# A change to a kernel

A Trainium2 kernel in raw Bass. Each change is traced through the code before it is run; then its result is given, and at the end why.

## The kernel

This version passes the check below. Parts that the changes do not touch are left out, as marked.

~~~python
import math
from contextlib import ExitStack
import concourse.bass as bass
from concourse import mybir
F32 = mybir.dt.float32
BF16 = mybir.dt.bfloat16
I32 = mybir.dt.int32
U32 = mybir.dt.uint32
U16 = mybir.dt.uint16
F32R = mybir.dt.float32r
ALU = mybir.AluOpType
ACT = mybir.ActivationFunctionType
AX = mybir.AxisListType
P = 125
D = 256
KC = D // 128
HEADS = 8
# ... lines 18 to 20 left out
ds = bass.ds
# ... lines 22 to 26 left out
        engines = (self.nc.sync, self.nc.scalar, self.nc.vector, self.nc.tensor, self.nc.gpsimd)
        for i, sem in enumerate(self.sems):
# ... lines 29 to 36 left out
    def sb(self, name, shape, dt=F32):
        return self.ctx.enter_context(self.nc.sbuf_tensor(f"{self.stage}_{name}", shape, dt))
# ... lines 39 to 51 left out
    def sem(self, name):
        self.sems.append(self.nc.alloc_semaphore(f"{self.stage}_{name}"))
        return self.sems[-1]
# ... lines 55 to 57 left out
def seen(count):
    return count + 1
class Chain:
    def __init__(self, eng, sem):
        self.eng, self.sem, self.base, self.n = eng, sem, 0, 0
# ... lines 63 to 94 left out
def wait_apart(eng, sem, value, passed):
    eng.wait_ge(sem, value)
    eng.sem_inc(passed, 1)
def split_high(dve, high, whole):
    return dve.tensor_copy(high.bitcast(F32R), whole)
def split_rest(dve, rest, whole, high):
    return dve.tensor_tensor(rest.bitcast(F32R), whole, high, ALU.subtract)
# ... lines 102 to 108 left out
def prepare(nc, io, dram, keep, NT):
    with ExitStack() as ctx:
# ... lines 111 to 143 left out
        def _(sp):
# ... lines 145 to 161 left out
            sp.dma_start(dram["edge_rows"][E:E + 512, :], dram["node_rows"][0:512, :]).then_inc(stored, 16)
# ... lines 163 to 172 left out
        def _(dve):
# ... lines 174 to 185 left out
            with dve.Fori(0, NT, 1) as t:
# ... lines 187 to 191 left out
            with dve.Fori(0, NT, 1) as t:
# ... lines 193 to 197 left out
            with dve.Fori(0, NT // 2, 1) as g:
# ... lines 199 to 205 left out
        def _(pe):
            pe.wait_ge(ident_ready, seen(1))
            pe.wait_ge(w_ready, seen(KC))
            with pe.Fori(0, NT // 2, 1) as g:
                for b in range(2):
                    pe.wait_ge(xn_copied[b], seen(g + 1))
                    pe.wait_ge(xnT_ready[b], seen(g))
                    for kc in range(KC):
                        last = pe.transpose(ps_t[b][:, kc, :], xn_tile[:, b, kc * 128:(kc + 1) * 128],
                                            keep["ident"][0:P, 0:P])
                    last.then_inc(xnT_in_psum[b], 1)
                for b in range(2):
                    pe.wait_ge(xnT_ready[b], seen(g + 1))
                    pe.wait_ge(xh_ready[b], seen(g))
                    for kc in range(KC):
                        last = pe.matmul(ps_h[b][:, 0:D + 2 * HEADS], xnT[:, b, kc, :], w[:, kc, :],
                                         start=(kc == 0), stop=(kc == KC - 1))
                    last.then_inc(xh_in_psum[b], 1)
        @block.scalar
        def _(act):
            with act.Fori(0, NT // 2, 1) as g:
                for b in range(2):
                    act.wait_ge(xn_ready, seen(2 * g + b + 1))
                    act.wait_ge(xnT_in_psum[b], seen(g))
                    act.activation(xn_tile[:, b, :], x_all[:, ds(2 * g + b, 1), :], ACT.Copy).then_inc(xn_copied[b], 1)
                for b in range(2):
                    act.wait_ge(xnT_in_psum[b], seen(g + 1))
                    act.wait_ge(xh_in_psum[b], seen(g))
                    act.activation(xnT[:, b], ps_t[b][:], ACT.Copy).then_inc(xnT_ready[b], 1)
class Group:
    def __init__(self, i, j, k, layer, n_groups):
        self.i = i
        self.b = k % 2
        count = lambda k: layer * (n_groups // 2 + (k % 2 == 0) * (n_groups % 2)) + (k // 2) + j
        self.m = count(k)
def pipeline(eng, layer, n_groups, steps):
    depth = max(lag for lag, _ in steps)
    def turn(k, j):
        for lag, f in steps:
            g = k - lag
            if isinstance(j, int) and not 0 <= g < n_groups:
                continue
            f(Group(g + 2 * j, j, g, layer, n_groups))
    pairs = (n_groups - depth) // 2
    for k in range(depth):
        turn(k, 0)
    with eng.Fori(0, pairs, 1) as j:
        turn(depth, j)
        turn(depth + 1, j)
    for k in range(depth + 2 * pairs, n_groups + depth):
        turn(k, 0)
def mix(nc, io, dram, keep, NT):
    N = io["x"].shape[0]
    L, _, FF = io["L0_mix_W1"].shape
    NG = NT // 2
    T2 = 2 * P
    FC = FF // 128
    SCALE = float(DH) ** -0.25
    uses = (NG // 2 + NG % 2, NG // 2)
    E_LOCAL = dram["src"].shape[1]
    with ExitStack() as ctx:
        k = Kit(nc, ctx, "mix")
        X = k.sb("X", [P, NT, D])
        at_w1 = 4 * (NT * D - 4 * KC * FF - 2 * FC * T2)
        (big, w1, w2, hL), (w1_high, w1_rest, w2_high, w2_rest, uT_high, uT_rest, hT_rest) = k.share(
            [("big", [128, NT, D]), ("w1", [128, KC, FF]), ("w2", [128, FC, D]), ("hL", [128, 2, KC, T2])],
            [("w1_high", [128, KC, FF]), ("w1_rest", [128, KC, FF]), ("w2_high", [128, FC, D]), ("w2_rest", [128, FC, D]),
             ("uT_high", [128, 2, FC, T2]), (None, at_w1), ("uT_rest", [128, 2, FC, T2]), (None, 4 * (4 * KC * FF // 2 - 2 * FC * T2)),
             ("hT_rest", [128, 2, KC, T2])])
        kT_all = big[:].rearrange("p t d -> p (t d)")[:, 0:KC * N].rearrange("p (k n) -> p k n", k=KC)
        extra = big[0:P]
        wq, wk, wv, wo = (k.sb(n, [128, KC, D]) for n in ("wq", "wk", "wv", "wo"))
        ln = k.sb("ln", [128, 4, KC])
        bo, b2 = k.sb("bo", [128, 1, D]), k.sb("b2", [P, 1, D])
        b1 = k.sb("b1", [128, FC])
        stats = k.sb("stats", [P, NT, 6])
        mean, var = k.sb("mean", [P, NT, 1]), k.sb("var", [P, NT])
        rstd = k.sb("rstd", [P, NT, 1])
        rtmp = k.sb("rtmp", [P, 2, NT])
        xhat = k.sb("xhat", [P, 2, 2, D])
        hT = k.sb("hT", [128, 2, KC, T2])
        kexp = k.sb("kexp", [128, 2, KC, T2])
        kt = k.sb("kt", [P, 2, 2, D])
        vt = k.sb("vt", [P, 2, 2, D])
        kmaxs, ksums = k.sb("kmaxs", [128, KC, NG]), k.sb("ksums", [128, KC, NG])
# ... lines 291 to 297 stand in the diff
        wm = k.sb("wm", [128, KC, D])
        qmax = k.sb("qmax", [P, 2 * HEADS])
        qsum, qrec = k.sb("qsum", [P, 2 * HEADS]), k.sb("qrec", [P, 2 * HEADS])
        qs = kt
        qe = vt
        qT = kexp
        hT_high = k.sb("hT_high", [128, 2, KC, T2])
        u_raw = kexp
        ps = [k.ps(f"ps{i}", [128, 512]) for i in range(8)]
        def tok(bank):
            return bank[0:P, :].rearrange("p (t d) -> p t d", t=2)
        def feat(bank):
            return bank[:, 0:KC * T2].rearrange("p (k n) -> p k n", k=KC)
        pair = lambda name: [k.sem(f"{name}{b}") for b in range(2)]
        x_loaded = k.sem("x_loaded")
        wa_loaded, wb_loaded = k.sem("wa_loaded"), k.sem("wb_loaded")
        dve_done, stats0_done = k.sem("dve_done"), k.sem("stats0_done")
        res1_done, res2_done = k.sem("res1_done"), k.sem("res2_done")
        q_max_taken, q_summed, q_inverted = pair("q_max_taken"), pair("q_summed"), pair("q_inverted")
        const_ready = k.sem("const_ready")
        xhat_ready, xT_in_psum, hT_ready, h_stored = pair("xhat_ready"), pair("xT_in_psum"), pair("hT_ready"), pair("h_stored")
        k_in_psum, kmax_taken, k_copied = pair("k_in_psum"), pair("kmax_taken"), pair("k_copied")
        kbias_ready = k.sem("kbias_ready")
        h_loaded, kexp_ready, kx_in_psum, k_ready = pair("h_loaded"), pair("kexp_ready"), pair("kx_in_psum"), pair("k_ready")
        v_in_psum, v_ready, ctx_done = pair("v_in_psum"), pair("v_ready"), pair("ctx_done")
        ctx_ready, wm_in_psum, wm_ready = k.sem("ctx_ready"), k.sem("wm_in_psum"), k.sem("wm_ready")
        h_loaded2, q_in_psum, q_shifted, q_exped, q_ready = (pair(n) for n in ("h_loaded2_", "q_in_psum", "q_shifted", "q_exped", "q_ready"))
        qT_in_psum, qT_ready, attn_in_psum, attn_taken = pair("qT_in_psum"), pair("qT_ready"), pair("attn_in_psum"), pair("attn_taken")
        xhat2_ready, x1T_in_psum, h2T_ready = pair("xhat2_ready"), pair("x1T_in_psum"), pair("h2T_ready")
        up_in_psum, gelu_done = ([k.sem(f"{n}{f}") for f in range(FC // 2)] for n in ("up_in_psum", "gelu_done"))
        down_in_psum, down_taken = pair("down_in_psum"), pair("down_taken")
        bias_added = k.sem("bias_added")
        w_high_done, w_split = k.sem("w_high_done"), k.sem("w_split")
        h_high_done, h_split = pair("h_high_done"), pair("h_split")
        u_high_done, u_split = ([k.sem(f"{n}{f}") for f in range(FC // 2)] for n in ("u_high_done", "u_split"))
        mix_stored = k.sem("mix_stored")
# ... lines 334 to 344 stand in the diff
        @block.sync
        def _(sp):
            sp.dma_start(ie[:], dram["src"]).then_inc(src_loaded, 16)
            sp.dma_start(X[:], dram["res"][0].rearrange("(t p) d -> p t d", p=P)).then_inc(x_loaded, 16)
            def load_first(l):
                for tile, name in ((wk, "Wk"), (wv, "Wv"), (wq, "Wq"), (wo, "Wo")):
                    sp.dma_start(tile[:], io[f"L0_mix_{name}"][ds(l, 1)].rearrange("l (k p) n -> p (l k) n", p=128)).then_inc(wa_loaded, 16)
                for i, name in enumerate(("ln1_g", "ln1_b")):
                    sp.dma_start(ln[:, i, :], io[f"L0_mix_{name}"][ds(l, 1)].rearrange("l (k p) -> p (l k)", p=128),
                                 allow_slow_non_contiguous=True).then_inc(wa_loaded, 16)
                sp.dma_start(bo[:], io["L0_mix_bo"][ds(l, 1)][None].broadcast_to([128, 1, D])).then_inc(wa_loaded, 16)
            def load_feed(l):
                for i, name in enumerate(("ln2_g", "ln2_b")):
                    sp.dma_start(ln[:, 2 + i, :], io[f"L0_mix_{name}"][ds(l, 1)].rearrange("l (k p) -> p (l k)", p=128),
                                 allow_slow_non_contiguous=True).then_inc(wb_loaded, 16)
                sp.dma_start(w1[:], io["L0_mix_W1"][ds(l, 1)].rearrange("l (k p) n -> p (l k) n", p=128)).then_inc(wb_loaded, 16)
                sp.dma_start(w2[:], io["L0_mix_W2"][ds(l, 1)].rearrange("l (k p) n -> p (l k) n", p=128)).then_inc(wb_loaded, 16)
                sp.dma_start(b2[:], io["L0_mix_b2"][ds(l, 1)][None].broadcast_to([P, 1, D])).then_inc(wb_loaded, 16)
                sp.dma_start(b1[:], io["L0_mix_b1"][ds(l, 1)].rearrange("l (k p) -> p (l k)", p=128),
                             allow_slow_non_contiguous=True).then_inc(wb_loaded, 16)
            def layer(l):
                wait_apart(sp, res2_done, seen(l * (NG * 2)), passed_sp)
                load_feed(l)
                def store_h(g):
                    wait_apart(sp, hT_ready[g.b], seen(g.m + 1), passed_sp)
                    sp.dma_start(dram["hT"][ds(g.i, 1)].rearrange("g p k n -> p (g k) n"), hT[:, g.b]).then_inc(h_stored[g.b], 16)
                pipeline(sp, l, NG, [(0, store_h)])
                for b in range(2):
                    wait_apart(sp, h_stored[b], seen((l + 1) * (16 * uses[b])), passed_sp)
                def load_h(g):
                    wait_apart(sp, v_in_psum[g.b], seen(g.m), passed_sp)
                    wait_apart(sp, q_in_psum[g.b], seen(l * uses[g.b]), passed_sp)
                    sp.dma_start(hL[:, g.b], dram["hT"][ds(g.i, 1)].rearrange("g p k n -> p (g k) n")).then_inc(h_loaded[g.b], 16)
                pipeline(sp, l, NG, [(0, load_h)])
                def load_h2(g):
                    wait_apart(sp, q_in_psum[g.b], seen(g.m), passed_sp)
                    wait_apart(sp, v_in_psum[g.b], seen((l + 1) * uses[g.b]), passed_sp)
                    sp.dma_start(hL[:, g.b], dram["hT"][ds(g.i, 1)].rearrange("g p k n -> p (g k) n")).then_inc(h_loaded2[g.b], 16)
                pipeline(sp, l, NG, [(0, load_h2)])
            load_first(0)
            with sp.Fori(0, L - 1, 1) as l:
                layer(l)
                for b in range(2):
                    wait_apart(sp, q_in_psum[b], seen((l + 1) * uses[b]), passed_sp)
                wait_apart(sp, wm_ready, seen(l + 1), passed_sp)
                load_first(l + 1)
            layer(L - 1)
            sp.wait_ge(kbias_ready, seen(L))
            for b in range(2):
                sp.wait_ge(kexp_ready[b], seen(L * uses[b]))
                sp.wait_ge(down_in_psum[b], seen(L * uses[b]))
            sp.dma_start(extra, dram["x_plus_xn"].rearrange("(t p) d -> p t d", p=P)).then_inc(x_loaded, 16)
            sp.wait_ge(out_ready, seen(1))
            sp.dma_start(dram["mix_out"].rearrange("(t p) d -> p t d", p=P), X[:]).then_inc(mix_stored, 16)
            sp.wait_ge(mix_stored, seen(16))
        @block.gpsimd
        def _(pool):
            pool.memset(zeros[:], 0.0).then_inc(const_ready, 1)
            pool.memset(same_head[:], 1.0).then_inc(const_ready, 1)
            pool.wait_ge(const_ready, seen(2))
            pool.affine_select(out=same_head[:], in_=same_head[:], compare_op=ALU.is_ge, fill=0.0,
                               base=0, pattern=[[-DH, 4], [0, DH]], channel_multiplier=1).then_inc(const_ready, 1)
            pool.wait_ge(const_ready, seen(3))
            pool.affine_select(out=same_head[:], in_=same_head[:], compare_op=ALU.is_ge, fill=0.0,
                               base=DH - 1, pattern=[[DH, 4], [0, DH]], channel_multiplier=-1).then_inc(const_ready, 1)
# ... lines 410 to 456 stand in the diff
                pool.wait_ge(got_stored[b], (turns + (b < rest)) * 16)
            pool.wait_ge(got_a_stored, (turns + (rest > 0)) * 16)
        def layer_norm_stats(dve, chain, g):
            for t in range(2):
                chain.step(dve.bn_stats(stats[:, ds(2 * g.i + t, 1), :], X[:, ds(2 * g.i + t, 1), :]))
        @block.vector
        def _(dve):
            dve.wait_ge(x_loaded, seen(16))
            stats0 = Chain(dve, stats0_done)
            def first_stats(g):
                stats0.at(g.i * 2)
                layer_norm_stats(dve, stats0, g)
            pipeline(dve, 0, NG, [(0, first_stats)])
            dve.wait_ge(stats0_done, seen(2 * NG))
            chain = Chain(dve, dve_done)
            per_layer = 2 * (AGGREGATE_STEPS + RSQRT_STEPS) + 6
            with dve.Fori(0, L, 1) as l:
                chain.at(dve.snap(l * per_layer))
                dve.wait_ge(res2_done, seen(l * (2 * NG)))
                aggregate_stats(dve, chain, mean[:, :, 0], var[:], stats, D)
                rsqrt_eps(dve, chain, rstd[:, :, 0], var[:], (rtmp[:, 0, :], rtmp[:, 1, :]))
                def norm(ready, done):
                    def f(g):
                        dve.wait_ge(done[g.b], seen(g.m))
                        for t in range(2):
                            last = dve.tensor_scalar(xhat[:, g.b, t:t + 1, :], X[:, ds(2 * g.i + t, 1), :], mean[:, ds(2 * g.i + t, 1), 0],
                                                     rstd[:, ds(2 * g.i + t, 1), 0], ALU.subtract, ALU.mult)
                        last.then_inc(ready[g.b], 1)
                    return f
                def key_max(g):
                    dve.wait_ge(k_copied[g.b], seen(g.m + 1))
                    dve.tensor_reduce(kmaxs[:, :, ds(g.i, 1)], kT_all[:, :, ds(g.i * T2, T2)], AX.X, ALU.max).then_inc(kmax_taken[g.b], 1)
                for b in range(2):
                    dve.wait_ge(x1T_in_psum[b], seen(l * uses[b]))
                pipeline(dve, l, NG, [(0, norm(xhat_ready, xT_in_psum)), (2, key_max)])
                for b in range(2):
                    dve.wait_ge(kmax_taken[b], seen((l + 1) * uses[b]))
                chain.link(dve.tensor_reduce(kmax[:], kmaxs[:], AX.X, ALU.max))
                dve.tensor_scalar(kbias[:], kmax[:], -SCALE, None, ALU.mult).then_inc(kbias_ready, 1)
                def take_k(g):
                    dve.wait_ge(kx_in_psum[g.b], seen(g.m + 1))
                    dve.wait_ge(ctx_done[g.b], seen(g.m))
                    dve.tensor_copy(kt[:, g.b], tok(ps[g.b])).then_inc(k_ready[g.b], 1)
                for b in range(2):
                    wait_apart(dve, q_exped[b], seen(l * uses[b]), passed_dve)
                pipeline(dve, l, NG, [(0, take_k)])
                for b in range(2):
                    dve.wait_ge(ctx_done[b], seen((l + 1) * uses[b]))
                for kc in range(KC):
                    last = dve.tensor_tensor(ctxT[:, kc, :], ps[4][:, kc * 128:(kc + 1) * 128],
                                             same_head[:].rearrange("p a b -> p (a b)"), ALU.mult)
                last.then_inc(ctx_ready, 1)
                chain.link(dve.tensor_reduce(ksum[:], ksums[:], AX.X, ALU.add))
                chain.link(dve.reciprocal(krec[:], ksum[:]))
                dve.wait_ge(wm_in_psum, seen(l + 1))
                for kc in range(KC):
                    chain.step(dve.tensor_scalar(wm[:, kc, :], ps[5][:, kc * D:(kc + 1) * D], krec[:, kc:kc + 1], None, ALU.mult))
                dve.wait_ge(wa_loaded, seen((l + 1) * (16 * 7)))
                chain.link(dve.tensor_scalar(bo[:], bo[:], 1.0 / HEADS, None, ALU.mult))
                dve.tensor_tensor(wm[:], wm[:], bo[:].broadcast_to([128, KC, D]), ALU.add).then_inc(wm_ready, 1)
                def per_head(ap):
                    return ap.rearrange("p t (h e) -> p (t h) e", e=DH)
                def largest(g):
                    dve.wait_ge(q_in_psum[g.b], seen(g.m + 1))
                    dve.tensor_reduce(qmax[:], per_head(tok(ps[g.b])), AX.X, ALU.max).then_inc(q_max_taken[g.b], 1)
                def shift(g):
                    dve.wait_ge(q_max_taken[g.b], seen(g.m + 1))
                    dve.wait_ge(q_exped[g.b], seen(g.m))
                    dve.tensor_tensor(per_head(qs[:, g.b]), per_head(tok(ps[g.b])), qmax[:, :, None].broadcast_to([P, 2 * HEADS, DH]),
                                      ALU.subtract).then_inc(q_shifted[g.b], 1)
                def total(g):
                    dve.wait_ge(q_exped[g.b], seen(g.m + 1))
                    dve.tensor_reduce(qsum[:], per_head(qe[:, g.b]), AX.X, ALU.add).then_inc(q_summed[g.b], 1)
                def invert(g):
                    dve.wait_ge(q_summed[g.b], seen(g.m + 1))
                    dve.reciprocal(qrec[:], qsum[:]).then_inc(q_inverted[g.b], 1)
                def normalise(g):
                    dve.wait_ge(q_inverted[g.b], seen(g.m + 1))
                    dve.tensor_tensor(per_head(qe[:, g.b]), per_head(qe[:, g.b]), qrec[:, :, None].broadcast_to([P, 2 * HEADS, DH]),
                                      ALU.mult).then_inc(q_ready[g.b], 1)
                def residual(banks, ready, taken, bias, sem):
                    def f(g):
# ... lines 539 to 543 left out
                        if bias is None:
                            wait_apart(dve, taken[g.b], seen(g.m + 1), passed_dve)
                        else:
                            dve.wait_ge(taken[g.b], seen(g.m + 1))
                            dve.tensor_tensor(rows, rows, bias[:].broadcast_to([P, 2, D]), ALU.add).then_inc(bias_added, 1)
                            wait_apart(dve, bias_added, seen(l * NG + g.i + 1), passed_dve)
# ... lines 550 to 560 left out
                for i, (rest, whole, high) in enumerate(((w1_rest, w1, w1_high), (w2_rest, w2, w2_high))):
                    dve.wait_ge(w_high_done, seen(2 * l + i + 1))
                    split_rest(dve, rest[:], whole[:], high[:]).then_inc(w_split, 1)
# ... lines 564 to 569 left out
                def split_u(g):
# ... lines 571 to 574 left out
                    def rest(f):
# ... lines 576 to 580 left out
                    for f in range(1, FC // 2):
                        high(f)
                        rest(f - 1)
                    rest(FC // 2 - 1)
# ... lines 585 to 589 left out
        def _(pe):
            ident = keep["ident"]
            pe.wait_ge(const_ready, seen(4))
            with pe.Fori(0, L, 1) as l:
# ... lines 594 to 700 left out
        def _(act):
            with act.Fori(0, L, 1) as l:
# ... lines 703 to 767 left out
def segments(nc, io, dram, keep, NT, plan_steps):
# ... lines 769 to 775 left out
    with ExitStack() as ctx:
# ... lines 777 to 788 left out
        chunk_f, chunk_i = k.sb("chunk_f", [P, NT]), k.sb("chunk_i", [P, NT], U32)
# ... lines 790 to 792 left out
        last_f, last_i = k.sb("last_f", [P, NT]), k.sb("last_i", [P, NT], U32)
        part_f, part_i = k.sb("part_f", [P, NT]), k.sb("part_i", [P, NT], U32)
# ... lines 795 to 815 left out
        def _(sp):
# ... lines 817 to 819 left out
            sp.dma_start(AE[:], dram["a_edge"].rearrange("p (c h) -> p c h", h=HEADS)).then_inc(n["edges_loaded"], 16)
# ... lines 821 to 846 left out
        def _(pool):
# ... lines 848 to 856 left out
            for t in range(NT):
                pool.indirect_dma_start(rows[:, t, :], None, io["dst"].rearrange("(c e) -> c e", e=CH),
                                        bass.IndirectOffsetOnAxis(ap=chunk_i[:, t:t + 1], axis=0)).then_inc(n["rows_gathered"], 16)
# ... lines 860 to 865 left out
            for t in range(NT):
                pool.indirect_dma_start(m_scan[:, t, :], None, dram["scan"],
                                        bass.IndirectOffsetOnAxis(ap=last_i[:, t:t + 1], axis=0)).then_inc(n["m_gathered"], 16)
            for t in range(NT):
                pool.indirect_dma_start(m_carry[:, t, :], None, dram["carry"],
                                        bass.IndirectOffsetOnAxis(ap=part_i[:, t:t + 1], axis=0)).then_inc(n["m_gathered"], 16)
# ... lines 872 to 952 left out
def aggregate(nc, io, dram, keep, NT, plan_steps):
    W = D + HEADS
    R = 4
    with ExitStack() as ctx:
# ... lines 957 to 972 left out
        passed_sp = k.sem("passed_sp")
# ... lines 974 to 986 left out
        def in_turns(eng, parts):
# ... lines 988 to 990 left out
            def turns(i, j, n):
# ... lines 992 to 995 left out
                for b in range(n):
                    for (lag, f, field), to in zip(parts, regs):
                        step = i + b - lag
                        if not isinstance(j, int) or 0 <= step < plan_steps:
                            value = () if field is None else (eng.snap(to[b], min_val=0, max_val=limits[field]),)
                            f(j + step // R, step % R, *value)
            for i in range(0, first, R):
                turns(i, 0, R)
            with eng.Fori(0, (plan_steps - first) // R, 1) as j:
                turns(first, j, R)
            for i in range(plan_steps, plan_steps + depth, R):
                turns(i, 0, min(R, plan_steps + depth - i))
        @block.sync
        def _(sp):
            def load_dst(r, b, first):
                wait_apart(sp, sel_bf_ready[b], seen(r), passed_sp)
                sp.dma_start(dst4[:, b, :], dram["dst_pad"][ds(first, 512)].rearrange("(p c) -> p c", c=4)).then_inc(dst_loaded[b], 16)
            def load_rows(r, b, first):
                wait_apart(sp, msg_ready[b], seen(r), passed_sp)
                sp.dma_start(feats[:, b], dram["edge_rows"][ds(first, 512), :].rearrange("(p c) w -> p c w", c=4)).then_inc(rows_loaded[b], 16)
# ... lines 1016 to 1109 left out
def combine_and_route(nc, io, dram, keep, NT, CAP, SLOTS):
# ... lines 1111 to 1115 left out
    with ExitStack() as ctx:
# ... lines 1117 to 1134 left out
        slot_i = k.sb("slot_i", [P, NT], U32)
# ... lines 1136 to 1168 left out
        def _(pool):
# ... lines 1170 to 1180 left out
            for t in range(NT):
                pool.indirect_dma_start(dram["buf"], bass.IndirectOffsetOnAxis(ap=slot_i[:, t:t + 1], axis=0), rows[:, t, 0:D], None,
# ... lines 1183 to 1185 left out
        def _(dve):
# ... lines 1187 to 1215 left out
            with dve.Fori(0, NT, 1) as t:
# ... lines 1217 to 1220 left out
            with dve.Fori(0, NT, 1) as t:
# ... lines 1222 to 1261 left out
        def _(pe):
            pe.wait_ge(n["consts"], seen(6))
            pe.wait_ge(n["vecs_loaded"], seen(16 * 5))
            for ready, what, bank, done in (("out_ready", acc, ps_sum, "sum_in_psum"), ("squared", rows, ps_sq, "sq_in_psum")):
                pe.wait_ge(n[ready], seen(1))
                pe.matmul(bank[:, 0:D], ones[:], what[:, 0, 0:D], start=True, stop=False)
                with pe.Fori(1, NT - 1, 1) as t:
                    pe.matmul(bank[:, 0:D], ones[:], what[:, ds(t, 1), 0:D], start=False, stop=False, skip_group_check=True)
                pe.matmul(bank[:, 0:D], ones[:], what[:, NT - 1, 0:D], start=False, stop=True).then_inc(n[done], 1)
            with pe.Fori(0, NT // 2, 1) as g:
# ... lines 1272 to 1287 left out
        def _(act):
            act.wait_ge(n["centred"], seen(1))
            act.activation(rows[:, :, 0:D], acc[:, :, 0:D], ACT.Square).then_inc(n["squared"], 1)
            with act.Fori(0, NT // 2, 1) as g:
# ... lines 1292 to 1301 left out
def experts(nc, io, dram, keep, TILE, SLOTS):
# ... lines 1303 to 1308 left out
    with ExitStack() as ctx:
# ... lines 1310 to 1344 left out
        def loop(eng, *steps):
# ... lines 1346 to 1349 left out
            with eng.Fori(0, NX // 2 - 1, 1) as r:
# ... lines 1351 to 1355 left out
        def _(sp):
# ... lines 1357 to 1373 left out
            def store(c):
                sp.wait_ge(y_ready[c.b], seen(c.m + 1))
                sp.dma_start(ybuf[ds(c.i, 1)].rearrange("c p t d -> p (c t) d"), y[:, c.b]).then_inc(y_stored[c.b], 16)
            loop(sp, (0, load), (3, store))
# ... lines 1378 to 1380 left out
        def _(dve):
# ... lines 1382 to 1402 left out
            def split_u(c):
# ... lines 1404 to 1406 left out
                def rest(f):
# ... lines 1408 to 1412 left out
                for f in range(1, FC // 2):
                    high(f)
                    rest(f - 1)
                rest(FC // 2 - 1)
# ... lines 1417 to 1462 left out
def collect(nc, io, dram, keep, NT, out):
    LARGEST = 3.4028234663852886e38
    with ExitStack() as ctx:
        k = Kit(nc, ctx, "coll")
        x1, got = k.sb("x1", [P, NT, D]), k.sb("got", [P, NT, D])
        bound, real, finite, clean = (k.sb(n, [P, 2, D], dt) for n, dt in (("bound", F32), ("real", F32), ("finite", F32), ("clean", F32)))
        n = {name: k.sem(name) for name in ("x1_loaded", "stored")}
        gathered = [k.gather_sem(f"gathered{i}") for i in range(NT // 2)]
# ... lines 1471 to 1476 left out
        def _(sp):
            sp.dma_start(x1[:], x1_v).then_inc(n["x1_loaded"], 16)
            with sp.Fori(0, NT // 2, 1) as g:
# ... lines 1480 to 1483 left out
        def _(pool):
            for t in range(NT):
                pool.indirect_dma_start(got[:, t, :], None, dram["ybuf"], bass.IndirectOffsetOnAxis(ap=keep["slot"][:, t:t + 1], axis=0)).then_inc(gathered[t // 2], 16)
        @block.vector
        def _(dve):
# ... lines 1489 to 1491 left out
            for g in range(NT // 2):
                rows = got[:, 2 * g:2 * g + 2, :]
                dve.wait_ge(gathered[g], 32)
# ... lines 1495 to 1499 left out
                link(dve.copy_predicated(clean[:], real[:].bitcast(U32), bound[:]))
                link(dve.copy_predicated(clean[:], finite[:].bitcast(U32), rows))
                link(dve.tensor_tensor(x1[:, 2 * g:2 * g + 2, :], x1[:, 2 * g:2 * g + 2, :], clean[:], ALU.add))
                dve.sem_inc(ready, 1)
def graph_block_kernel(nc, io, out):
# ... lines 1505 to 1514 left out
    dram = {
        "src": io["src"].bitcast(U32).rearrange("(p c) -> p c", p=P),
# ... lines 1517 to 1519 left out
        "a_edge": scratch("a_edge_dram", (P, E // P * HEADS)),
# ... lines 1521 to 1524 left out
        "edge_rows": scratch("edge_rows_dram", (E + 512, D + HEADS)),
# ... lines 1526 to 1532 left out
    with ExitStack() as ctx:
        k = Kit(nc, ctx, "keep")
        keep = {
# ... lines 1536 to 1540 left out
            "slot": k.sb("slot", [P, NT], U32),
# ... lines 1542 to 1569 left out
~~~

## The check

Each version is built for the chip and then run in the instruction-level simulator with its race detector on. The run must end, and the outputs must be finite and agree with the reference within bounds. A version can fail by a data race, a semaphore race, a deadlock, NaN or inf, wrong values, a read of memory that it has not written, or a refusal by the build. The simulator fills memory that was never written with NaN and refuses most reads of bytes that still belong to an earlier tile.

## Change 1, to the kernel above

~~~diff
--- before.py
+++ after.py
@@ -291,7 +291,7 @@
         kmax, kbias = k.sb("kmax", [128, KC]), k.sb("kbias", [128, KC])
         ksum, krec = k.sb("ksum", [128, KC]), k.sb("krec", [128, KC])
         out_ready = k.sem("out_ready")
-        passed_sp, passed_dve, passed_pool = k.sem("passed_sp"), k.sem("passed_dve"), k.sem("passed_pool")
+        passed_sp, passed_dve = k.sem("passed_sp"), k.sem("passed_dve")
         zeros = k.sb("zeros", [P, 128])
         same_head = k.sb("same_head", [128, 4, DH])
         ctxT = k.sb("ctxT", [128, KC, 128])
@@ -334,11 +334,10 @@
         ie = k.sb("src_idx", [P, E_LOCAL], U32)
         GC = 8
         GB = 3
-        idx_tile = k.sb("idx_tile", [P, GB, GC], U32)
         got = k.sb("got", [P, GB, GC, D + HEADS])
         got_a = k.sb("got_a", [P, GB, GC, HEADS])
         got_a_ready = k.sem("got_a_ready")
-        src_loaded, idx_copied = k.sem("src_loaded"), [k.sem(f"idx_copied{b}") for b in range(GB)]
+        src_loaded = k.sem("src_loaded")
         gathered, got_stored = ([k.gather_sem(f"{n}{b}") for b in range(GB)] for n in ("gathered", "got_stored"))
         got_a_stored = k.gather_sem("got_a_stored")
         block = k.start()
@@ -410,47 +409,34 @@
             edge_rows = dram["edge_rows"][0:P * E_LOCAL, :].rearrange("(p c) w -> p c w", p=P)
             pool.wait_ge(src_loaded, seen(16))
             fills = E_LOCAL // GC
-            def gather(r, b):
-                if not isinstance(r, int) or r > 0:
+            def gather(f):
+                r, b = f // GB, f % GB
+                if r:
                     pool.wait_ge(gathered[b], r * (16 * GC))
                     pool.wait_ge(got_stored[b], r * 16)
-                pool.tensor_copy(idx_tile[:, b, :], ie[:, ds((GB * r + b) * GC, GC)]).then_inc(idx_copied[b], 1)
-                wait_apart(pool, idx_copied[b], seen(r + 1), passed_pool)
                 for c in range(GC):
+                    e = f * GC + c
                     pool.indirect_dma_start(got[:, b, c, :], None, dram["node_rows"],
-                                            bass.IndirectOffsetOnAxis(ap=idx_tile[:, b, c:c + 1], axis=0)).then_inc(gathered[b], 16)
-            def store(r, b):
-                if not isinstance(r, int) or r > 0:
+                                            bass.IndirectOffsetOnAxis(ap=ie[:, e:e + 1], axis=0)).then_inc(gathered[b], 16)
+            def store(f):
+                r, b = f // GB, f % GB
+                if b == 0 and r:
                     pool.wait_ge(got_a_stored, r * 16)
                 pool.wait_ge(gathered[b], (r + 1) * (16 * GC))
-                pool.dma_start(edge_rows[:, ds((GB * r + b) * GC, GC), :], got[:, b]).then_inc(got_stored[b], 16)
+                pool.dma_start(edge_rows[:, f * GC:(f + 1) * GC, :], got[:, b]).then_inc(got_stored[b], 16)
                 pool.tensor_copy(got_a[:, b], got[:, b, :, D:]).then_inc(got_a_ready, 1)
             def store_a(r, n):
-                wait_apart(pool, got_a_ready, seen(GB * r + n), passed_pool)
-                pool.dma_start(dram["a_edge"][:, ds(r * (GB * GC * HEADS), n * GC * HEADS)],
+                pool.wait_ge(got_a_ready, seen(GB * r + n))
+                pool.dma_start(dram["a_edge"][:, r * (GB * GC * HEADS):(r * GB + n) * GC * HEADS],
                                got_a[:, 0:n].rearrange("p b c h -> p (b c h)")).then_inc(got_a_stored, 16)
-            gather(0, 0)
-            gather(0, 1)
-            store(0, 0)
-            gather(0, 2)
-            store(0, 1)
-            with pool.Fori(1, fills // GB, 1) as r:
-                gather(r, 0)
-                store(r - 1, 2)
-                store_a(r - 1, GB)
-                gather(r, 1)
-                store(r, 0)
-                gather(r, 2)
-                store(r, 1)
+            for f in range(fills + 1):
+                if f < fills:
+                    gather(f)
+                if f > 0:
+                    store(f - 1)
+                if f > 1 and (f - 1) % GB == 0:
+                    store_a((f - 1) // GB - 1, GB)
             turns, rest = fills // GB, fills % GB
-            if rest:
-                gather(turns, 0)
-            store(turns - 1, 2)
-            store_a(turns - 1, GB)
-            for b in range(rest):
-                if b:
-                    gather(turns, b)
-                store(turns, b)
             if rest:
                 store_a(turns, rest)
             for b in range(GB):
~~~

### Trace

1. The diff, hunk by hunk.
   - Hunk 1: semaphore `passed_pool` is removed; `passed_sp` and `passed_dve` stay.
   - Hunk 2: SBUF tile `idx_tile` and the semaphores `idx_copied` are removed; `got`, `got_a`, `gathered`, `got_stored`, `got_a_ready` and `got_a_stored` stay.
   - Hunk 3: the Pool stream changes. `gather`, `store` and `store_a` take Python integers, the `Fori` becomes a Python loop over `f`, the indirect offsets come from `ie`, the waits change from `wait_apart` to `wait_ge`, and the call order is rewritten.

2. Removed names. The printed uses of `idx_tile`, `idx_copied` and `passed_pool` all lie in the removed lines of hunk 3. The omitted lines of `mix` after it belong to the Vector, Tensor and Scalar streams, and they cannot be inspected. SBUF use only shrinks, so no space sum is needed.

3. The new index operand. Does `ie[:, e:e + 1]` hold data before it is read? Its writer is `sp.dma_start(ie[:], dram["src"]).then_inc(src_loaded, 16)`, and Pool runs `pool.wait_ge(src_loaded, seen(16))` before any gather. The full increment of 16 has then arrived, which by the Trainium skill's DMA page means that all the data has landed. The tile is `[P, E_LOCAL]` of U32. The largest `e` is `(fills - 1) * 8 + 7`, which is below `E_LOCAL`. The form matches `slot_i[:, t:t + 1]`, a U32 column of a wider SBUF tile. The removed wait on `idx_copied` protected a copy that no longer exists, so as a guard on the index it is not missed.

4. Addresses of the stores. `edge_rows[:, f * GC:(f + 1) * GC, :]` equals the old `(GB * r + b) * GC` range, because `f = 3r + b`. The `a_edge` slice starts at `r * 192`, since `GB * GC * HEADS` is 3 × 8 × 8. It ends at `(r * 3 + n) * 64`, a width of `n * 64`. That matches `got_a[:, 0:n]`, flattened to n × 8 × 8. Shapes and destinations close.

5. The base of the semaphores used here. `gathered`, `got_stored` and `got_a_stored` come from `gather_sem`, whose body is left out. Their waits carry no `seen`. `collect` waits for 32 on a gather semaphore that two gathers of 16 increment, and the closing Pool lines wait for `(turns + (rest > 0)) * 16` on `got_a_stored`. These counts are plain completions from zero, so 16 on `got_a_stored` needs one finished `store_a`.

6. First trips by hand.
   - f = 0: `gather(0)` fills slot 0; no store.
   - f = 1: `gather(1)` fills slot 1. `store(0)` has r = 0 and b = 0, skips the `got_a_stored` wait, waits for `gathered[0]` at 128, stores, and copies into `got_a[:, 0]`. The `store_a` guard fails on `f > 1`.
   - f = 2: `gather(2)`, then `store(1)`. (2 − 1) % 3 is 1, so no `store_a`.
   - f = 3: `gather(3)` has r = 1 and b = 0, and waits for `gathered[0]` ≥ 128 and `got_stored[0]` ≥ 16, both supplied by work already issued. Then `store(2)` makes the third `got_a` copy. (3 − 1) % 3 is 2, so no `store_a`, although all three slots of `got_a` now have their copies issued.

7. Trip f = 4, if `fills` is at least 4. `gather(4)` has r = 1 and b = 1, and waits for `gathered[1]` ≥ 128 and `got_stored[1]` ≥ 16; `gather(1)` and `store(1)` supply these. Next comes `store(3)`, with r = 1 and b = 0. Its first line is `if b == 0 and r:` followed by `pool.wait_ge(got_a_stored, r * 16)`, a wait for 16.
   Has any `store_a` been issued by then? The guard `if f > 1 and (f - 1) % GB == 0` is true for the first time at f = 4, and `store_a((f - 1) // GB - 1, GB)`, which is `store_a(0, 3)`, stands after `store(f - 1)` in the loop body. The only increment of `got_a_stored` is inside `store_a`, on this same Pool stream. Pool therefore waits for a DMA that only a later Pool instruction issues. The replaced order ran `store_a(r - 1, GB)` before `gather(r, 1)` and `store(r, 0)`, so it had no such cycle.

8. Does a small edge count avoid it? `E_LOCAL` is not given as a number. With `fills` = 3 the loop ends at f = 3, where `store(2)` runs and the guard is false. `rest` is 0, so the trailing `store_a(turns, rest)` is skipped too. Then the closing `pool.wait_ge(got_a_stored, (turns + (rest > 0)) * 16)` waits for 16 with no `store_a` issued. With `fills` of 4 or more, step 7 applies. The replaced code already ran `store(0, 0)`, `store(0, 1)` and `store(turns - 1, 2)`, so fewer than three fills is not a case it served. Pool hangs in each case.

9. Later trips for completeness. At f = 7, `store(6)` would wait for 32 before `store_a(1)`: the same cycle again. When `rest` is 0 the last turn's `store_a` is also never issued, because (fills − 1) % 3 is 2.

10. Reuse of `got` after the Pool copy. `pool.tensor_copy(got_a[:, b], got[:, b, :, D:])` reads slot b, and the next gather into b waits for `gathered[b]` and `got_stored[b]`, neither of which is incremented by that copy. Is the read ordered before the DMA write? In the old stream the `idx_copied` wait covered a later Pool copy. The Trainium skill says that consecutive Pool instructions are not a barrier between the eight Q7 cores, so the removed wait leaves a possible exposure at f = 3, ahead of the hang. Before `gather(3)`, however, come all of `gather(2)` and `store(1)`, and `store(1)` waits for `gathered[1]` at 128. That gap in time is not a formal order. How a DMA issued by Pool is ordered against an earlier Pool read is not stated, so this stays possible only.

11. The wait in `store_a`. `pool.wait_ge(got_a_ready, seen(GB * r + n))` asks for three copies at r = 0, and three precede it. At f = 4 `store(3)` would add a fourth, which a greater-or-equal wait tolerates. This wait is never the blocker.

12. Weighing. The self-wait of Pool on `got_a_stored` at f = 4 is certain on every schedule, and the case of three fills hangs at the closing wait. The reuse of `got` in step 10 would come earlier but is only possible. The forecast is a hang: Pool never passes `store(3)`, so the edge rows and scores are never completed and the stage does not end.

Verdict before the run: it deadlocks (chance of passing: 2 in 100).

### Result

The version failed with a data race.

~~~text
RaceCondition: Single-core race (core 0)
WRITE(mix_got) without proper synchronization with prior op READ(mix_got) which is Pool instruction #30, but this WRITE is only synchronized with Pool instructions through #11. The current op is SDMA packets on SWDGE queue 0 (qPoolDynamic) engines 8,9,10,11,12 (#26 on engine 0).
Prior Instruction I-887 :  PL TensorCopy out=[dt.float32@mix_got_a_set:[[192, 125], [1, 64]]] in=[dt.float32@mix_got_set+256:[[6336, 125], [264, 8], [1, 8]]]  update:S[mix_got_a_ready]++1
Current Instruction I-919 :  PL DMACopy out=[dt.float32@mix_got_set:[[6336, 125], [1, 264]]] in=[dt.float32@node_rows_dram_set:[[264, 6250], [1, 264]], dt.uint32@mix_src_idx_set+24:[[1600, 125], [1, 1]], R[Pool_last_index_917]] queue=qPoolDynamic mode=Copy oob_is_err=True cce_op=AluOpType.bypass single_packet=False ant_dge_precooked=False  update:S[mix_gathered0]+=16
~~~

## Trying a fix

Step 10 holds: instruction I-919, index offset 24, is the first gather of f = 3, writing what TensorCopy I-887 reads at +256 in slot 0. Each gather reusing a slot needs a wait on `got_a_ready`. Step 7's late `store_a` also holds, a hidden deadlock mended here too.

~~~diff
--- before.py
+++ after.py
@@ -415,4 +415,5 @@
                     pool.wait_ge(gathered[b], r * (16 * GC))
                     pool.wait_ge(got_stored[b], r * 16)
+                    pool.wait_ge(got_a_ready, seen(f - 1))
                 for c in range(GC):
                     e = f * GC + c
@@ -435,6 +436,6 @@
                 if f > 0:
                     store(f - 1)
-                if f > 1 and (f - 1) % GB == 0:
-                    store_a((f - 1) // GB - 1, GB)
+                if f > 0 and f % GB == 0:
+                    store_a(f // GB - 1, GB)
             turns, rest = fills // GB, fills % GB
             if rest:
~~~

At `gather(f)` exactly f − 1 copies are issued, including that of fill f − 3, so the new wait covers the slot's reader and leaves no increment uncounted. At f = 3 `store_a(0, 3)` now precedes `store(3)`; the last full turn runs at f = 3 × turns, and a remainder keeps its own call, so the closing counts agree. No memory is added. The remaining risk is a fault in left-out lines or in the plain waits replacing `wait_apart`; a pass is likely. Chance of passing: 85 in 100.

The patched version passed the check.

The run confirms that the race is gone and the stage ends; it was not run on a chip. The fault is cured with more order than needed: `seen(f - 1)` also waits for the copy of fill f − 2, in another slot, where `seen(f - 2)` would cover the slot's reader. The try's "Each gather reusing a slot needs a wait" is also too strong as a reason for a new wait in every such gather: with `store_a` moved, its own wait on `got_a_ready` at the end of a turn already covers the copies out of slots 1 and 2, so only the gathers into slot 0 lacked one. The form with the new wait only in the gathers into slot 0 was not run. The moved `store_a` passed only together with it; no run tested it alone.

## Why change 1 failed

The rule is that a DMA may overwrite bytes that a Pool instruction reads only after a wait that covers that read's completion, on the read's own semaphore or on one raised by work ordered after it, or after an explicit drain. `gather(3)` waits only for `gathered[0]` and `got_stored[0]`, both raised by DMAs, while the copy raises `got_a_ready`.

In the passing kernel the removed `wait_apart(pool, idx_copied[b], seen(r + 1), passed_pool)` gave the order. It waited on a later Pool copy over the same partitions, and Pool's FIFO holds per Q7 core.

On a chip, by the Trainium skill's GPSIMD page, completion gates only what waits on the semaphore. But eight gathers, a store and their waits lie between, so whether data would actually be overwritten is not settled.

The trace in hindsight. Step 10 reached the pair, even naming f = 3, but left it as "possible only", and step 12 ranked the hang above it. The false step was to call the pair only possible because the order of a Pool DMA against an earlier Pool read is not stated: without such an order only a semaphore path could have ordered it, and step 10 itself wrote that the copy increments neither semaphore on which `gather` waits. The race is also met at f = 3, one trip before the hang at f = 4.

The second fault, found by step 7, follows from the code, but no run showed it. The patched version does not have it, because it issues `store_a(0, 3)` at f = 3, after `store(2)` and before `store(3)`.

The three fills of step 8 and the case of step 9 with `rest` at 0 are other sizes. The row step of 1600 in the message for `mix_src_idx_set` gives 200 fills, so `rest` is 2 and the missing last `store_a` does not arise here. The guard `f % GB == 0` of the patched version would issue it at f = `fills` as well.

To carry over. When a change removes a semaphore wait, here together with a Pool copy, list every earlier read that this wait also ordered before a later write. A read by a Pool instruction with no remaining semaphore path and no drain before a later DMA write is a race for the checker, however far apart the two stand.
